# Attention main loop regrouped into double steps, with the whole side-work and FFN prefetch timetable rebuilt around it

A Trainium2 kernel in Tile, reviewed for correctness before it was run.

## The reference

~~~python
import numpy as np
import jax
import jax.numpy as jnp
def _softmax(x, axis=-1):
    return jax.nn.softmax(x, axis=axis)
def _gelu(x):
    return jax.nn.gelu(x, approximate=True)
def _silu(x):
    return jax.nn.silu(x)
def _sigmoid(x):
    return jax.nn.sigmoid(x)
def _layernorm(x, axis=-1, eps=1e-05):
    m = jnp.mean(x, axis=axis, keepdims=True)
    v = jnp.var(x, axis=axis, keepdims=True)
    return (x - m) / jnp.sqrt(v + eps)
def _scatter_add(tgt, idx, src, axis=0):
    return tgt.at[idx].add(src)
def _segment_sum(src, seg, n):
    return jax.ops.segment_sum(src, seg, n)
kernel_name = 'mk_seq_preln_d1_jaxref_r4_9ed6d1'
def setup_inputs(seed: int=0):
    np.random.seed(seed)
    _w = jnp.asarray
    def _L0_attn_setup():
        import jax, jax.numpy as jnp
        import numpy as np
        DIM = 256
        HEADS = 16
        DIM_HEAD = 64
        DIM_INNER = HEADS * DIM_HEAD
        def rms_norm(x, gamma):
            eps = 1e-12
            norm = jnp.maximum(jnp.linalg.norm(x, axis=-1, keepdims=True), eps)
            return x / norm * x.shape[-1] ** 0.5 * (gamma + 1.0)
        key = jax.random.key(seed)
        k1, k2, k3 = jax.random.split(key, 3)
        x = jax.random.normal(k1, (2, 512, DIM), dtype=jnp.float32)
        gamma = jnp.zeros((DIM,), dtype=jnp.float32)
        w_qkv = jax.random.normal(k2, (DIM, DIM_INNER * 3), dtype=jnp.float32) * DIM ** (-0.5)
        w_out = jax.random.normal(k3, (DIM_INNER, DIM), dtype=jnp.float32) * DIM_INNER ** (-0.5)
        return {'x': x, 'gamma': gamma, 'w_qkv': w_qkv, 'w_out': w_out}
    _L0_attn_in = _L0_attn_setup()
    def _L0_ffn_setup():
        import jax, jax.numpy as jnp
        import numpy as np
        NUM_EXPERTS = 8
        TOP_K = 2
        key = jax.random.key(seed)
        ks = jax.random.split(key, 4)
        B, S, H, F = (4, 1024, 256, 1024)
        x = jax.random.normal(ks[0], (B, S, H), dtype=jnp.float32)
        router_w = jax.random.normal(ks[1], (H, NUM_EXPERTS), dtype=jnp.float32) * 0.02
        w1 = jax.random.normal(ks[2], (H, F), dtype=jnp.float32) * 0.02
        b1 = jnp.zeros((F,), dtype=jnp.float32)
        w2 = jax.random.normal(ks[3], (F, H), dtype=jnp.float32) * 0.02
        b2 = jnp.zeros((H,), dtype=jnp.float32)
        return {'x': x, 'router_w': router_w, 'w1': w1, 'b1': b1, 'w2': w2, 'b2': b2}
    _L0_ffn_in = _L0_ffn_setup()
    _d = {'L0_attn_x': _L0_attn_in['x'], 'L0_attn_gamma': _L0_attn_in['gamma'], 'L0_attn_w_qkv': _L0_attn_in['w_qkv'], 'L0_attn_w_out': _L0_attn_in['w_out'], 'L0_ffn_router_w': _L0_ffn_in['router_w'], 'L0_ffn_w1': _L0_ffn_in['w1'], 'L0_ffn_b1': _L0_ffn_in['b1'], 'L0_ffn_w2': _L0_ffn_in['w2'], 'L0_ffn_b2': _L0_ffn_in['b2']}
    _x0 = _d['L0_attn_x']
    _d['L0_attn_x'] = jax.random.normal(jax.random.fold_in(jax.random.key(seed), 1), (8, 512, 256), dtype=_x0.dtype)
    del _x0
    return _d
def reference(L0_attn_x, L0_attn_gamma, L0_attn_w_qkv, L0_attn_w_out, L0_ffn_router_w, L0_ffn_w1, L0_ffn_b1, L0_ffn_w2, L0_ffn_b2):
    def _L0_attn_ref(x, gamma, w_qkv, w_out):
        import jax, jax.numpy as jnp
        import numpy as np
        DIM = 256
        HEADS = 16
        DIM_HEAD = 64
        DIM_INNER = HEADS * DIM_HEAD
        def rms_norm(x, gamma):
            eps = 1e-12
            norm = jnp.maximum(jnp.linalg.norm(x, axis=-1, keepdims=True), eps)
            return x / norm * x.shape[-1] ** 0.5 * (gamma + 1.0)
        b, n, _ = x.shape
        scale = DIM_HEAD ** (-0.5)
        xn = rms_norm(x, gamma)
        qkv = xn @ w_qkv
        qkv = qkv.reshape(b, n, 3, HEADS, DIM_HEAD)
        qkv = jnp.transpose(qkv, (2, 0, 3, 1, 4))
        q, k, v = (qkv[0], qkv[1], qkv[2])
        q = q * scale
        sim = jnp.einsum('bhid,bhjd->bhij', q, k)
        attn = jax.nn.softmax(sim, axis=-1)
        out = jnp.einsum('bhij,bhjd->bhid', attn, v)
        out = jnp.transpose(out, (0, 2, 1, 3)).reshape(b, n, DIM_INNER)
        return out @ w_out
    def _L0_ffn_ref(x, router_w, w1, b1, w2, b2):
        import jax, jax.numpy as jnp
        import numpy as np
        NUM_EXPERTS = 8
        TOP_K = 2
        B, S, H = x.shape
        xt = x.reshape(-1, H)
        router_logits = jnp.matmul(xt, router_w)
        router_probs = jax.nn.softmax(router_logits, axis=-1)
        top_k_probs, top_k_indices = jax.lax.top_k(router_probs, TOP_K)
        top_k_probs = top_k_probs / jnp.sum(top_k_probs, axis=-1, keepdims=True)
        one_hot = jax.nn.one_hot(top_k_indices, NUM_EXPERTS, dtype=xt.dtype)
        combine = jnp.einsum('tk,tke->te', top_k_probs, one_hot)
        expert_out = jnp.matmul(jax.nn.gelu(jnp.matmul(xt, w1) + b1), w2) + b2
        out = expert_out * jnp.sum(combine, axis=-1, keepdims=True)
        return out.reshape(B, S, H)
    x = L0_attn_x
    x = x + _L0_attn_ref(_layernorm(x, axis=-1), L0_attn_gamma, L0_attn_w_qkv, L0_attn_w_out)
    x = x + _L0_ffn_ref(_layernorm(x, axis=-1), L0_ffn_router_w, L0_ffn_w1, L0_ffn_b1, L0_ffn_w2, L0_ffn_b2)
    return x
_drawn_inputs = setup_inputs
def setup_inputs(seed=0):
    import zlib
    import numpy as np
    out = dict(_drawn_inputs(seed))
    spreads = {'L0_attn_gamma': (0.0, 0.416), 'L0_ffn_b1': (0.0, 0.1), 'L0_ffn_b2': (0.0, 0.1)}
    factors = {'L0_ffn_router_w': 8.0}
    for name, (base, spread) in spreads.items():
        noise = np.random.default_rng([zlib.crc32(name.encode()), seed]).standard_normal(out[name].shape)
        drawn = base * np.exp(spread * noise) if base else spread * noise
        out[name] = jnp.asarray(drawn.astype(out[name].dtype))
    for name, factor in factors.items():
        out[name] = (out[name] * factor).astype(out[name].dtype)
    return out
~~~

## The kernel before

This version passed the check below.

~~~python
from contextlib import ExitStack
from math import log
import concourse.bass as bass
import concourse.tile as tile
from concourse import mybir
from concourse.bass import ts
from concourse.masks import make_identity
from concourse._compat import with_exitstack
F32 = mybir.dt.float32
F32R = mybir.dt.float32r
F16 = mybir.dt.float16
U32 = mybir.dt.uint32
AF = mybir.ActivationFunctionType
ALU = mybir.AluOpType
AX = mybir.AxisListType
PSUM = bass.MemoryType.PSUM
DRAM = bass.MemoryType.DRAM
HEADS = 16
DH = 64
LN_EPS = 1e-5
NORM_EPS = 1e-12
P = 128
LAG = 4
RING = 2
VW = 130
WARM = 40
EARLY = 3
XB = 3
class Ordered:
    def __init__(self, tc, engine, on=False):
        self.tc, self.engine, self.on, self.last = tc, engine, on, None
    def __getattr__(self, name):
        method = getattr(self.engine, name)
        def issue(*args, **kw):
            i = method(*args, **kw)
            if self.on:
                if self.last is not None:
                    self.tc.add_manual_dep(
                        i.ins, self.last.name,
                        mybir.DependencyInfo(
                            mybir.DependencyClass.NoSync, mybir.DependencyReason.DATA
                        ),
                        reason="order",
                    )
            self.last = i.ins
            return i
        return issue
class Core:
    def __init__(self, tc):
        nc = tc.nc
        self.tensor = Ordered(tc, nc.tensor, True)
        self.vector, self.scalar = Ordered(tc, nc.vector), Ordered(tc, nc.scalar)
        self.gpsimd, self.sync = Ordered(tc, nc.gpsimd), Ordered(tc, nc.sync)
    def keep_order(self, on):
        for e in (self.vector, self.scalar, self.gpsimd, self.sync):
            e.on = on
@with_exitstack
def preln_block(
    ctx: ExitStack,
    tc: tile.TileContext,
    x: bass.AP,
    gamma: bass.AP,
    w_qkv: bass.AP,
    w_out: bass.AP,
    router_w: bass.AP,
    w1: bass.AP,
    b1: bass.AP,
    w2: bass.AP,
    b2: bass.AP,
    out: bass.AP,
):
    nc = Core(tc)
    nc.keep_order(True)
    B, S, D = x.shape
    INNER = HEADS * DH
    NE = router_w.shape[1]
    NF = w1.shape[1] // P
    NT = S // P
    NC = D // P
    NP = HEADS // 2
    NTA = B * NT
    const = ctx.enter_context(tc.tile_pool(name="const", bufs=1))
    stat = ctx.enter_context(tc.tile_pool(name="stat", bufs=1))
    tiny = ctx.enter_context(tc.tile_pool(name="tiny", bufs=3))
    stage = ctx.enter_context(tc.tile_pool(name="stage", bufs=6))
    dram = ctx.enter_context(tc.tile_pool(name="dram", bufs=1, space=DRAM))
    xr = x.rearrange("b (t p) d -> b p t d", p=P)
    outr = out.rearrange("b (t p) d -> b p t d", p=P)
    xs = {}
    def load_x(b, queues=(nc.sync,)):
        xs[b] = const.tile([P, NT, D], F32, tag="x", name=f"x{b}", bufs=XB)
        for i, q in enumerate(queues):
            rows = ts(i, NT // len(queues))
            q.dma_start(out=xs[b][:, rows, :], in_=xr[b][:, rows, :])
    def staged(name, src, eng, shape=(NC, 512)):
        t = stage.tile([P, *shape], F32, tag="stage", name=name)
        eng.dma_start(out=t, in_=src)
        return t
    wqkv_r = w_qkv.rearrange("(c p) f -> p c f", p=P)
    load_x(0, (nc.sync, nc.scalar))
    gam = const.tile([P, NC], F32, name="gam")
    nc.sync.dma_start(out=gam, in_=gamma.rearrange("(c p) -> p c", p=P))
    raw = {}
    for name, off, eng in (
        ("q0", 0, nc.scalar), ("k0", INNER, nc.sync), ("v0", 2 * INNER, nc.sync),
        ("v1", 2 * INNER + 512, nc.sync), ("q1", 512, nc.sync), ("k1", INNER + 512, nc.sync),
    ):
        raw[name] = staged(f"w_{name}", wqkv_r[:, :, off : off + 512], eng)
    for b in range(1, XB):
        load_x(b)
    w_r = const.tile([P, NC, NE], F32, name="w_r")
    b_1 = const.tile([P, NF], F32, name="b_1")
    b_2 = const.tile([P, D], F32, name="b_2")
    def load_small():
        nc.sync.dma_start(out=w_r, in_=router_w.rearrange("(c p) e -> p c e", p=P))
        nc.sync.dma_start(out=b_1, in_=b1.rearrange("(c p) -> p c", p=P))
        nc.sync.dma_start(out=b_2, in_=b2.partition_broadcast(P))
    ident = const.tile([P, P], F32, name="ident")
    make_identity(tc.nc, ident)
    halves = const.tile([P, 2, NT], F32, name="halves")
    nc.vector.memset(halves[:, 0, :], -0.5)
    nc.vector.memset(halves[:, 1, :], 0.5)
    ones = const.tile([P, P], F32R, name="ones")
    nc.vector.memset(ones.bitcast(F32), 1.0)
    gam1 = const.tile([P, NC], F32, name="gam1")
    first = const.tile([P, 1], F32, name="first")
    nc.scalar.activation(first, ones[:, 0:1].bitcast(F32), AF.Exp)
    wqk = [const.tile([P, NC, 2, INNER], F32R, tag=f"big{i}", name=f"wqk{i}") for i in range(2)]
    wr = const.tile([P, NC, 2 * NE], F32R, name="wr")
    def split(hi, lo, src, eng):
        nc.scalar.copy(hi, src)
        return lambda: eng.tensor_tensor(lo, src, hi.bitcast(F32), ALU.subtract)
    def part_qk(n, half, c):
        hi, lo = (w[:, c, "qk".index(n), ts(half, 512)] for w in wqk)
        return hi, lo, raw[f"{n}{half}"][:, c]
    x2d = [dram.tile([P, NT, D], F32, tag=f"x2_{b}", name=f"x2_{b}") for b in range(B)]
    yTd = [dram.tile([P, NC, 2, S], F32, tag=f"yT_{b}", name=f"yT_{b}") for b in range(B)]
    comb = stat.tile([P, B, NT], F32, name="comb")
    with ExitStack() as att:
        work = att.enter_context(tc.tile_pool(name="work", bufs=1))
        e_p = att.enter_context(tc.tile_pool(name="e", bufs=3))
        hl_p = att.enter_context(tc.tile_pool(name="hl", bufs=4))
        o_p = att.enter_context(tc.tile_pool(name="o", bufs=2))
        ps_s = att.enter_context(tc.tile_pool(name="ps_s", bufs=2, space=PSUM))
        ps_o = att.enter_context(tc.tile_pool(name="ps_o", bufs=1, space=PSUM))
        ps_m = att.enter_context(tc.tile_pool(name="ps_m", bufs=3, space=PSUM))
        QK = [
            [work.tile([P, 2, S], F32R, tag=f"{n}{r}", name=f"{n}{r}") for n in ("QT", "KT")]
            for r in range(RING)
        ]
        VT = [work.tile([P, HEADS, VW], F16, tag=f"VT{r}", name=f"VT{r}") for r in range(NT)]
        wv = [work.tile([P, NC, INNER], F32R, tag=f"wv{i}", name=f"wv{i}") for i in range(2)]
        wo = [work.tile([P, NP, D], F32R, tag=f"wo{i}", name=f"wo{i}") for i in range(2)]
        xnT, O, OT, po, hT = {}, {}, {}, {}, {}
        made = {}
        def done(*what):
            made[what] = made.get(what, 0) + 1
        def need(n, *what):
            assert made.get(what, 0) == n, (what, made.get(what))
        def bank(name):
            return ps_m.tile([P, S], F32, tag="pm", name=name)
        scales, wsq = {}, {}
        def square_wv(c, j):
            if j not in wsq:
                wsq[j] = stage.tile([P, NC, 512], F32R, tag="stage", name=f"wsq{j}")
            nc.scalar.activation(
                wsq[j][:, c, :], raw[f"v{j}"][:, c, :], AF.Square, scale=gam1[:, c : c + 1]
            )
        def sum_wv(j):
            pn = bank(f"pn{j}")
            for i in range(4):
                for c in range(NC):
                    nc.tensor.matmul(
                        pn[:, 2 * i : 2 * i + 2], wsq[j][:, c, ts(i, P)], ones[:, 0:2],
                        start=(c == 0 and i == 0), stop=(c == NC - 1), skip_group_check=True,
                    )
            return None, lambda: find_scales(j, pn[:, 0:8].rearrange("p (i two) -> p i two", two=2))
        def find_scales(j, pn):
            v = nc.vector
            n2 = stat.tile([P, 4], F32, name=f"n2_{j}")
            v.tensor_scalar(n2, pn[:, :, 0], 1e-30, 1e36, ALU.max, ALU.min)
            u = stat.tile([P, 4], U32, name=f"u_{j}")
            v.tensor_scalar(u, n2.bitcast(U32), 23, None, ALU.logical_shift_right)
            v.tensor_scalar(u, u, 3, None, ALU.add)
            v.tensor_scalar(u, u, 1, None, ALU.logical_shift_right)
            s = stat.tile([P, 4], U32, name=f"s_{j}")
            v.tensor_scalar(s, u, -1, 202, ALU.mult, ALU.add)
            si = stat.tile([P, 4], U32, name=f"si_{j}")
            v.tensor_scalar(si, u, 52, None, ALU.add)
            v.tensor_scalar(s, s, 23, None, ALU.logical_shift_left)
            v.tensor_scalar(si, si, 23, None, ALU.logical_shift_left)
            scales[j] = s.bitcast(F32), si.bitcast(F32)
        diag = {}
        def place_scales(j):
            diag[j] = stage.tile([P, 4, P], F32R, tag="stage", name=f"dg{j}")
            for i in range(4):
                nc.scalar.activation(
                    diag[j][:, i, :], ident, AF.Copy, scale=scales[j][0][:, i : i + 1]
                )
        def spread_scales(j):
            ps = bank(f"ps{j}")
            for i in range(4):
                nc.tensor.matmul(ps[:, ts(i, P)], ones, diag[j][:, i, :], start=True, stop=True)
            return None, lambda: [scale_wv(c, j, ps) for c in range(NC)]
        def scale_wv(c, j, ps):
            rv = raw[f"v{j}"][:, c, :]
            nc.vector.tensor_tensor(rv, rv, ps, ALU.mult)
            done("scaled", c, j)
        def split_qk1(n, c, eng):
            split(*part_qk(n, 1, c), eng)()
            done("wqk")
        def split_wv(c, j, eng):
            need(1, "scaled", c, j)
            cols = ts(j, 512)
            split(wv[0][:, c, cols], wv[1][:, c, cols], raw[f"v{j}"][:, c, :], eng)()
            done("wv", j)
        raw_o = {}
        def load_wo(j):
            wo_r = w_out.rearrange("(c p) d -> p c d", p=P)
            raw_o[j] = staged(f"w_o{j}", wo_r[:, ts(j, 4), :], nc.sync, (4, D))
        def split_wo(k):
            t = raw_o[k // 4][:, k % 4, :]
            nc.vector.tensor_scalar(t, t, scales[k // 4][1][:, k % 4 : k % 4 + 1], None, ALU.mult)
            split(wo[0][:, k, :], wo[1][:, k, :], t, nc.vector)()
            done("wo", k // 4)
        def split_wr():
            split(wr[:, :, 0:NE], wr[:, :, NE : 2 * NE], w_r, nc.vector)()
            done("wr")
        norm1, norm2 = {}, {}
        def new_norm(norm, b, tag):
            norm[b] = [tiny.tile([P, NT], F32, tag=f"{n}{tag}", name=n) for n in ("nm", "ssq")]
        def square(nm, ssq, xt, t):
            sq = e_p.tile([P, D], F32, tag="sq", name="sq", bufs=1)
            c = slice(t, t + 1)
            nc.scalar.activation(sq, xt[:, t, :], AF.Square, bias=nm[:, c], accum_out=ssq[:, c])
        def sums1(b, t):
            if b not in norm1:
                norm1[b] = [tiny.tile([P, NT, 2], F32, tag="mv", name="mv")]
            stats = tiny.tile([P, 6], F32, tag="stats", name="stats")
            nc.vector.bn_stats(stats, xs[b][:, t, :])
            nc.vector.bn_aggr(norm1[b][0][:, t, :], stats)
        def scale1(b):
            var = norm1[b][0][:, :, 1]
            t = tiny.tile([P, 2, NT], F32, tag="pow1", name="pow1")
            nc.vector.tensor_scalar_add(t[:, 0, :], var, LN_EPS)
            nc.vector.tensor_scalar(t[:, 1, :], var, float(D), 1e-30, ALU.mult, ALU.max)
            nc.gpsimd.tensor_tensor(t, t, halves, ALU.pow)
            norm1[b] += [None, t[:, 1, :], t[:, 0, :]]
        def scale1_rest(b):
            norm, rstd = norm1[b][2:]
            nc.vector.tensor_mul(norm, norm, rstd)
            nc.vector.tensor_scalar_max(norm, norm, NORM_EPS)
            nc.vector.reciprocal(norm, norm)
            nc.vector.scalar_tensor_tensor(norm, rstd, float(D) ** 0.5, norm, ALU.mult, ALU.mult)
        xn = {}
        def normalize(norm, b, t, tag):
            if t == 0:
                xn[tag, b] = work.tile([P, NT, D], F32, tag="xn", name=f"{tag}{b}")
            nm, _, sc = norm[b][:3]
            done("xn", tag, b)
            c = slice(t, t + 1)
            mean, op = (nm[:, t, 0:1], ALU.subtract) if tag == "x" else (nm[:, c], ALU.add)
            nc.vector.tensor_scalar(
                xn[tag, b][:, t, :], xs[b][:, t, :], mean, sc[:, c], op, ALU.mult
            )
        def transpose_x(b, c):
            if c == 0:
                xnT[b] = work.tile([P, NC, 2, S], F32R, tag="xnT", bufs=2, name=f"xnT{b}")
            pt = bank("pt")
            need(NT, "xn", "x", b)
            for t in range(NT):
                nc.tensor.transpose(pt[:, ts(t, P)], xn["x", b][:, t, ts(c, P)], ident)
            g = gam1[:, c : c + 1]
            hi, lo = xnT[b][:, c, 0, :], xnT[b][:, c, 1, :]
            return (
                lambda: nc.scalar.activation(hi, pt, AF.Copy, scale=g),
                lambda: (
                    nc.vector.scalar_tensor_tensor(
                        lo, pt, g, hi.bitcast(F32), ALU.mult, ALU.subtract
                    ),
                    done("xnT", b),
                ),
            )
        PARTS = ((0, 0), (1, 0), (0, 1))
        def make_v(b, t, j):
            pm = bank("pv")
            need(NC, "xnT", b)
            need(NC, "wv", j)
            assert b == 0 or made.get(("pv", b - 1), 0) >= 16 * (j + 1)
            k = 0
            for c in range(NC):
                for i, m in PARTS:
                    nc.tensor.matmul(
                        pm, xnT[b][:, c, i, ts(t, P)], wv[m][:, c, ts(j, 512)],
                        start=(k == 0), stop=(k == 3 * NC - 1),
                    )
                    k += 1
            vt = VT[t][:, 8 * j : 8 * j + 8, :]
            src = pm.rearrange("p (h e) -> p h e", e=DH)
            return (
                lambda: nc.scalar.copy(vt[:, :, 0:DH], src),
                lambda: (
                    nc.vector.tensor_tensor(
                        vt[:, :, DH + 2 : VW], src, vt[:, :, 0:DH], ALU.subtract
                    ),
                    done("v", b, j),
                ),
            )
        def project_qk(pair, n):
            b, p = divmod(pair, NP)
            need(NC, "xnT", b)
            if p >= NP // 2:
                need(2 * NC, "wqk")
            pm = bank("pqk")
            for k in range(3 * NC):
                c, (i, m) = k // 3, PARTS[k % 3]
                nc.tensor.matmul(
                    pm, wqk[m][:, c, n, ts(p, P)], xnT[b][:, c, i, :],
                    start=(k == 0), stop=(k == 3 * NC - 1),
                )
            dst = QK[pair % RING][n]
            hi, lo, scale = dst[:, 0, :], dst[:, 1, :], (DH**-0.5, 1.0)[n]
            return (
                lambda: nc.scalar.activation(hi, pm, AF.Copy, scale=scale),
                lambda: (
                    nc.vector.scalar_tensor_tensor(
                        lo, pm, scale, hi.bitcast(F32), ALU.mult, ALU.subtract
                    ),
                    done("qk", pair),
                ),
            )
        def scores(n):
            pair, t = divmod(n, NT)
            need(2, "qk", pair)
            q, k = QK[pair % RING]
            ps = ps_s.tile([P, 2, S], F32, tag="ps", name="ps")
            for j, (i, m) in enumerate(PARTS):
                for h in range(2):
                    r = ts(h, DH)
                    nc.tensor.matmul(
                        ps[:, h, :], q[r, i, ts(t, P)], k[r, m, :], start=(j == 0), stop=(j == 2)
                    )
            mx = tiny.tile([P, 2], F32, tag="mx", name="mx", bufs=4)
            e = e_p.tile([P, 2, S], F32, tag="e", name="e")
            hl = hl_p.tile([P, 2, 2, S], F16, tag="hl", name="hl")
            hT[n] = hl_p.tile([P, 2, 2, NT, P], F16, tag="hT", name="hT")
            def top():
                nc.vector.tensor_reduce(mx, ps, AX.X, ALU.max, negate=True)
            def exp():
                for h in range(2):
                    nc.scalar.activation(e[:, h, :], ps[:, h, :], AF.Exp, bias=mx[:, h : h + 1])
            def parts():
                nc.scalar.copy(hl[:, 0], e)
                for h in range(2):
                    nc.gpsimd.tensor_tensor(hl[:, 1, h], e[:, h, :], hl[:, 0, h], ALU.subtract)
                nc.sync.dma_start(
                    out=hT[n].rearrange("p i h c q -> p (i h c) q"),
                    in_=hl.rearrange("p i h s -> p (i h s)"),
                    transpose=True,
                )
            return top, exp, parts
        def weigh(n):
            pair, t = divmod(n, NT)
            b, p = divmod(pair, NP)
            need(NT, "v", b, p // 4)
            done("pv", b)
            if t % 2 == 0:
                po[n // 2] = ps_o.tile([P, 2, 2, DH + 1], F32, tag="po", name="po")
            dst, a = po[n // 2][:, t % 2], hT.pop(n)
            for h in range(2):
                for c in range(NT):
                    v = VT[c][:, 2 * p + h, :]
                    for i, w, m in ((0, v[:, 0 : DH + 1], DH + 1), (0, v[:, DH + 2 : VW], DH),
                                    (1, v[:, 0 : DH + 1], DH + 1)):
                        nc.tensor.matmul(
                            dst[:, h, 0:m], a[:, i, h, c, :], w,
                            start=(t % 2 == 0 and h == 0 and c == 0 and i == 0 and m == DH + 1),
                            stop=(t % 2 == 1 and h == 1 and c == NT - 1 and i == 1),
                            skip_group_check=True,
                        )
        def divide(k):
            pair, t = k // 2, k % 2 * 2
            rden = tiny.tile([P, 2, 2, 1], F32, tag="rden", name="rden")
            nc.vector.reciprocal(rden, po[k][:, :, :, DH : DH + 1])
            if t == 0:
                O[pair] = o_p.tile([P, NT, 2, DH], F32, tag="O", name=f"O{pair}")
            nc.vector.tensor_tensor(
                O[pair][:, t : t + 2], po.pop(k)[:, :, :, 0:DH],
                rden.to_broadcast([P, 2, 2, DH]), ALU.mult,
            )
            done("O", pair)
        def transpose_o(pair):
            need(2, "O", pair)
            pt = bank("pot")
            o = O.pop(pair).rearrange("p t h d -> p t (h d)")
            for t in range(NT):
                nc.tensor.transpose(pt[:, ts(t, P)], o[:, t, :], ident)
            OT[pair] = stage.tile([P, 2, S], F32R, tag="stage", name=f"OT{pair}")
            hi, lo = OT[pair][:, 0, :], OT[pair][:, 1, :]
            return (
                lambda: nc.scalar.copy(hi, pt),
                lambda: (
                    nc.vector.tensor_tensor(lo, pt, hi.bitcast(F32), ALU.subtract),
                    done("o", pair // 4),
                ),
            )
        def project(b, half, t):
            pm = bank("pp")
            need(NP // 2, "o", 2 * b + half)
            need(NP // 2, "wo", half)
            k = 0
            for p in range(half * NP // 2, (half + 1) * NP // 2):
                o = OT[b * NP + p]
                for i, m in PARTS:
                    nc.tensor.matmul(
                        pm[:, :D], o[:, i, ts(t, P)], wo[m][:, p, :],
                        start=(k == 0), stop=(k == 3 * NP // 2 - 1),
                    )
                    k += 1
            xt = xs[b][:, t, :]
            if half == 0:
                return None, lambda: nc.vector.tensor_tensor(xt, pm[:, :D], xt, ALU.add)
            if t == 0:
                new_norm(norm2, b, 2)
            nm = norm2[b][0][:, t : t + 1]
            def add():
                nc.vector.scalar_tensor_tensor(
                    xt, pm[:, :D], 1.0, xt, ALU.mult, ALU.add, accum_out=nm
                )
                nc.vector.tensor_scalar_mul(nm, nm, -1.0 / D)
                if t == NT - 1:
                    nc.gpsimd.dma_start(out=x2d[b], in_=xs[b])
            return None, add
        def square2(b, t):
            square(*norm2[b][:2], xs[b], t)
        def scale2(b):
            t = tiny.tile([P, NT], F32, tag="pow2", name="pow2")
            nc.vector.tensor_scalar(t, norm2[b][1], 1.0 / D, LN_EPS, ALU.mult, ALU.add)
            nc.gpsimd.tensor_tensor(t, t, halves[:, 0, :], ALU.pow)
            norm2[b].append(t)
        yTs, lgT = {}, {}
        def transpose_y(b, c):
            py = bank("py")
            need(NT, "xn", "y", b)
            for t in range(NT):
                nc.tensor.transpose(py[:, ts(t, P)], xn["y", b][:, t, ts(c, P)], ident)
            yT = stage.tile([P, 2, S], F32R, tag="stage", name=f"yT{b}_{c}")
            yTs[b, c] = yT
            hi, lo = yT[:, 0, :], yT[:, 1, :]
            def high():
                nc.scalar.copy(hi, py)
            def low():
                nc.vector.tensor_tensor(lo, py, hi.bitcast(F32), ALU.subtract)
                done("yT", b)
                nc.gpsimd.dma_start(out=yTd[b][:, c], in_=yT.bitcast(F32))
            return high, low
        def router_logits(b):
            pl = bank("pl")
            need(NC, "yT", b)
            need(1, "wr")
            for c in range(NC):
                yT = yTs.pop((b, c))
                nc.tensor.matmul(
                    pl[0 : 2 * NE, :], wr[:, c, :], yT[:, 0, :],
                    start=(c == 0), stop=False, skip_group_check=True,
                )
                nc.tensor.matmul(
                    pl[0:NE, :], wr[:, c, 0:NE], yT[:, 1, :],
                    start=False, stop=(c == NC - 1), skip_group_check=True,
                )
            lgT[b] = e_p.tile([2 * NE, S], F32, tag="sq", name="lgT", bufs=1)
            return lambda: nc.scalar.copy(lgT[b], pl[0 : 2 * NE, :]), None
        def transpose_logits(b):
            pr = bank("pr")
            for t in range(NT):
                nc.tensor.transpose(
                    pr[:, ts(t, 2 * NE)], lgT[b][:, ts(t, P)], ident[0 : 2 * NE, 0 : 2 * NE]
                )
            lg = tiny.tile([P, NT, 2 * NE], F32, tag="lg", name="lg")
            lgs[b] = lg
            return None, lambda: nc.vector.tensor_copy(lg, pr[:, 0 : NT * 2 * NE])
        lgs = {}
        def route(b):
            prob = tiny.tile([P, NT, NE], F32, tag="prob", name="prob")
            one = tiny.tile([P, NT, 1], F32, tag="one", name="one")
            best = tiny.tile([P, NT, 8], F32, tag="best", name="best")
            tops, v = best[:, :, 0:2], nc.vector
            ones8 = one.to_broadcast([P, NT, NE])
            def best_of(t):
                v.max(best[:, t, :], prob[:, t, :])
            return [
                lambda: v.tensor_tensor(
                    prob, lgs[b][:, :, 0:NE], lgs[b][:, :, NE : 2 * NE], ALU.add
                ),
                lambda: v.tensor_reduce(one, prob, AX.X, ALU.max),
                lambda: v.tensor_tensor(prob, prob, ones8, ALU.subtract),
                lambda: nc.scalar.activation(prob, prob, AF.Exp),
                lambda: v.tensor_reduce(one, prob, AX.X, ALU.add),
                lambda: v.reciprocal(one, one),
                lambda: v.tensor_tensor(prob, prob, ones8, ALU.mult),
                lambda: [best_of(t) for t in range(NT)],
                lambda: v.tensor_reduce(one, tops, AX.X, ALU.add),
                lambda: v.reciprocal(one, one),
                lambda: v.tensor_tensor(tops, tops, one.to_broadcast([P, NT, 2]), ALU.mult),
                lambda: v.tensor_reduce(comb[:, b, :], tops, AX.X, ALU.add),
            ]
        routes = {}
        def route_step(b, k):
            if k == 0:
                routes[b] = route(b)
            routes[b][k]()
        def both(fn, *args):
            for part in fn(*args):
                if part is not None:
                    part()
        cold = e_p.tile([P, 256], F16, tag="sq", name="cold", bufs=1)
        nc.gpsimd.memset(cold, 0.0)
        warm = bank("warm")
        for i in range(WARM):
            nc.tensor.matmul(warm[:, 0:256], cold[:, 0:P], cold, start=True, stop=True)
        for r in range(NT):
            nc.gpsimd.memset(VT[r][:, :, DH : DH + 2], 1.0)
        for t in range(NT):
            sums1(0, t)
        nc.vector.tensor_scalar_add(gam1, gam, 1.0)
        scale1(0)
        lows = [split(*part_qk("q", 0, c), nc.vector) for c in range(NC)]
        lows += [split(*part_qk("k", 0, c), nc.gpsimd) for c in range(NC)]
        for low in lows:
            low()
        scale1_rest(0)
        for t in range(NT):
            normalize(norm1, 0, t, "x")
        for c in range(NC):
            square_wv(c, 0)
        parts = [transpose_x(0, c) for c in range(NC)]
        for high, _ in parts:
            high()
        for _, low in parts:
            low()
        _, scales0 = sum_wv(0)
        for n in range(2):
            both(project_qk, 0, n)
        scales0()
        place_scales(0)
        NS = B * NP * NT
        units = {}
        def at(step, pos, fn, *args):
            units.setdefault((step, pos), []).append((fn, args))
        at(0, "b", spread_scales, 0)
        for c in range(NC):
            at(1, "d", split_wv, c, 0, (nc.vector, nc.gpsimd)[c])
            at(2, "d", square_wv, c, 1)
            at(6, "d", split_qk1, "q", c, nc.vector)
            at(7, "d", split_qk1, "k", c, (nc.vector, nc.gpsimd)[c])
            at(8, "d", split_wv, c, 1, (nc.vector, nc.gpsimd)[c])
        at(3, "b", sum_wv, 1)
        at(5, "d", place_scales, 1)
        at(6, "b", spread_scales, 1)
        at(6, "d", load_small)
        for j in range(2):
            at(10 + 2 * j, "d", load_wo, j)
        at(9, "d", split_wr)
        for k in range(NP):
            at(13 + k, "d", split_wo, k)
        for b in range(B):
            s0 = 32 * b
            for p in range(NP):
                at(s0 + 4 * p - 4, "a", project_qk, b * NP + p, 0)
                at(s0 + 4 * p - 3, "a", project_qk, b * NP + p, 1)
                if (b, p) != (B - 1, NP - 1):
                    at(s0 + 4 * p + LAG + 5, "b", transpose_o, b * NP + p)
            for t in range(NT):
                at(s0 + (23, 26, 27, 34)[t], "a", project, b, 0, t)
                step, pos = ((3, "b"), (6, "a"), (15, "a"), (18, "a"))[t]
                at(s0 + step if b else (10, 11, 14, 15)[t], pos, make_v, b, t, 1)
                step, pos = ((-13, "b"), (-10, "a"), (-2, "a"), (-1, "a"))[t]
                at(s0 + step if b else (2, 2, 3, 3)[t], pos, make_v, b, t, 0)
            if b + 1 < B:
                for t in range(NT):
                    at(s0 + (39, 42, 43, 46)[t], "a", project, b, 1, t)
                    at(s0 + (40, 43, 44, 47)[t], "d", square2, b, t)
                    at(s0 + 49 + t // 2, "d", normalize, norm2, b, t, "y")
                    at(s0 + 4 + t, "d", sums1, b + 1, t)
                    at(s0 + 9 + t // 2, "d", normalize, norm1, b + 1, t, "x")
                at(s0 + 48, "d", scale2, b)
                if b + XB < B:
                    at(s0 + 52, "d", load_x, b + XB)
                for c in range(NC):
                    at(s0 + 52 + c, "b", transpose_y, b, c)
                    at(s0 + 12 + c, "b", transpose_x, b + 1, c)
                at(s0 + 56, "b", router_logits, b)
                at(s0 + 58, "b", transpose_logits, b)
                for k in range(12):
                    at(s0 + 59 + k // 2, "d", route_step, b, k)
                at(s0 + 8, "d", scale1, b + 1)
                at(s0 + 8, "d", scale1_rest, b + 1)
        for step in (-4, -3):
            del units[step, "a"]
        def run(step, pos):
            later = []
            for fn, args in units.pop((step, pos), []):
                parts = fn(*args)
                if parts and pos != "d":
                    later.append(parts)
            return later
        def finish(later):
            for parts in later:
                for part in parts:
                    if part is not None:
                        part()
        yT, x2, hs, res, ffn_w, ffn_raw, wide = {}, {}, {}, {}, {}, {}, {}
        def load_w(n, j):
            if n not in ffn_w:
                shape = [P, 2, NC, NF * P] if n == 1 else [P, 2, NF, D]
                ffn_w[n] = const.tile(shape, F32R, tag=f"big{n - 1}", name=f"w{n}s")
            if n == 1:
                if j == 0:
                    ffn_raw[n] = work.tile([P, 2, NC, 512], F32, tag="xnT", bufs=2, name="w_1")
                t = ffn_raw[n][:, j]
                src = w1.rearrange("(c p) f -> p c f", p=P)[:, :, ts(j, 512)]
            else:
                pool, tag = ((const, "x"), (work, "xn"))[j]
                bufs = {"bufs": XB} if j == 0 else {}
                t = pool.tile([P, NT, D], F32, tag=tag, name=f"w_2{j}", **bufs)
                src = w2.rearrange("(c p) d -> p c d", p=P)[:, ts(j, 4), :]
            nc.sync.dma_start(out=t, in_=src)
            ffn_raw[n, j] = t
        def split_w(n, j, i):
            w, t = ffn_w[n], ffn_raw[n, j]
            if n == 1:
                split(w[:, 0, i, ts(j, 512)], w[:, 1, i, ts(j, 512)], t[:, i, :], nc.vector)()
            else:
                r, q = slice(4 * j + 2 * i, 4 * j + 2 * i + 2), slice(2 * i, 2 * i + 2)
                split(w[:, 0, r, :], w[:, 1, r, :], t[:, q, :], nc.vector)()
        def load_y(b):
            yT[b] = []
            both_c = work.tile([P, NC, 2, S], F32R, tag="xnT", bufs=2, name=f"y_{b}")
            for c in range(NC):
                t = both_c[:, c]
                nc.sync.dma_start(out=t.bitcast(F32), in_=yTd[b][:, c])
                yT[b].append(t)
        def load_x2(b):
            x2[b] = hl_p.tile([P, NT, D], F32, tag="hl", name=f"x2s_{b}")
            nc.sync.dma_start(out=x2[b], in_=x2d[b])
        def expand(b, f):
            if f < NT and b % 2 == 0:
                if f % 2 == 0:
                    wide[b, f // 2] = work.tile(
                        [P, 2, 2, S], F32R, tag=f"wv{f // 2}", name=f"h{b}_{f}"
                    )
                t = wide[b, f // 2][:, f % 2]
            elif f < NT:
                t = work.tile([P, 2, S], F32R, tag=f"VT{f}", name=f"h{b}_{f}")
            elif b % 2:
                t = hl_p.tile([P, 2, S], F32R, tag="hT", name=f"h{b}_{f}")
            else:
                tag = f"{('QT', 'KT')[f % 2]}{(f - NT) // 2}"
                t = work.tile([P, 2, S], F32R, tag=tag, name=f"h{b}_{f}")
            hs[b, f] = t[:, 0, :], t[:, 1, :]
            ph = ps_s.tile([P, 2, S], F32, tag="ps", name="ph")[:, 0, :]
            k = 0
            for c in range(NC):
                for i, m in PARTS:
                    nc.tensor.matmul(
                        ph, ffn_w[1][:, m, c, ts(f, P)], yT[b][c][:, i, :],
                        start=(k == 0), stop=(k == 3 * NC - 1),
                    )
                    k += 1
            h = e_p.tile([P, S], F32, tag="e", name="h")
            hi, lo = hs[b, f]
            def gelu():
                for dst in (h, hi):
                    nc.scalar.activation(dst, ph, AF.Gelu_apprx_tanh, bias=b_1[:, f : f + 1])
            return gelu, lambda: nc.vector.tensor_tensor(lo, h, hi.bitcast(F32), ALU.subtract)
        def contract(b, t):
            if t == 0:
                res[b] = hl_p.tile([P, NT, D], F32, tag="hl", name=f"res{b}")
            pf = bank("pf")
            k = 0
            for f in range(NF):
                for i, m in PARTS:
                    nc.tensor.matmul(
                        pf[:, :D], hs[b, f][i][:, ts(t, P)], ffn_w[2][:, m, f, :],
                        start=(k == 0), stop=(k == 3 * NF - 1),
                    )
                    k += 1
            r = res[b][:, t, :]
            nc.vector.tensor_tensor(r, pf[:, :D], b_2, ALU.add)
            nc.vector.scalar_tensor_tensor(
                r, r, comb[:, b, t : t + 1], x2[b][:, t, :], ALU.mult, ALU.add
            )
            nc.sync.dma_start(out=outr[b][:, t, :], in_=r)
        for j in range(2):
            at(NS - 12, "d", load_w, 1, j)
            at(NS - 10, "d", load_w, 2, j)
        for n in (1, 2):
            for j in range(2):
                for i in range(2):
                    at(NS - 5 + 2 * j + i + 2 * (n - 1), "d", split_w, n, j, i)
        at(NS - 2, "d", load_y, 0)
        for f in range(EARLY):
            at(NS + f, "b", expand, 0, f)
        lows = []
        def take_lows():
            for low in lows:
                low()
            lows.clear()
        def take_highs(groups):
            for high, low in groups:
                if high is not None:
                    high()
                if low is not None:
                    lows.append(low)
        for n in range(NS + LAG + 1):
            if n < NS:
                top, exp, parts = scores(n)
                top()
            take_lows()
            groups = run(n, "a")
            if n < NS:
                exp()
                parts()
            if 0 <= n - LAG < NS:
                weigh(n - LAG)
            groups += run(n, "b")
            if 0 <= n - LAG < NS and n % 2:
                divide((n - LAG) // 2)
            take_highs(groups)
            run(n, "d")
        take_lows()
        for n in range(NS + LAG + 1, NS + 40):
            for pos in "abd":
                finish(run(n, pos))
        b = B - 1
        tail = []
        for t in range(NT):
            tail += [(both, project, b, 1, t), None]
        tail += [(square2, b, t) for t in range(NT)] + [(scale2, b), None, None]
        tail += [(normalize, norm2, b, t, "y") for t in range(NT)] + [None, None]
        for c in range(NC):
            tail += [(both, transpose_y, b, c), None]
        tail += [(both, router_logits, b), None, None, (both, transpose_logits, b), None]
        tail += [(route_step, b, k) for k in range(12)]
        nc.scalar.activation(first, ones[:, 0:1].bitcast(F32), AF.Gelu_apprx_tanh)
        later = expand(0, EARLY)
        both(transpose_o, B * NP - 1)
        finish([later])
        def step(fn, *args):
            fn(*args)
            if tail:
                item = tail.pop(0)
                if item is not None:
                    item[0](*item[1:])
        for bb in range(B + 1):
            for k in range(NT):
                for f in (2 * k, 2 * k + 1) if bb < B else ():
                    if bb or f > EARLY:
                        step(both, expand, bb, f)
                if bb > 0:
                    step(contract, bb - 1, k)
                if bb < B and k == 0:
                    load_x2(bb)
                if bb + 1 < B and k == 1:
                    load_y(bb + 1)
        assert not units, units
_INS = [
    "L0_attn_x", "L0_attn_gamma", "L0_attn_w_qkv", "L0_attn_w_out", "L0_ffn_router_w",
    "L0_ffn_w1", "L0_ffn_b1", "L0_ffn_w2", "L0_ffn_b2",
]
_OUTS = [((8, 512, 256), "float32")]
def kernel(**inputs):
    import numpy as _np
    import concourse.bacc as _bacc
    import concourse.tile as _tile
    from concourse import mybir as _mybir
    from concourse.bass_utils import run_bass_kernel_spmd as _run
    nc = _bacc.Bacc("TRN2", target_bir_lowering=False, num_devices=1)
    arrays, args = {}, []
    for name in _INS:
        a = _np.ascontiguousarray(inputs[name])
        arrays[f"in_{name}_dram"] = a
        args.append(
            nc.dram_tensor(
                f"in_{name}_dram", a.shape, _mybir.dt.from_np(a.dtype), kind="ExternalInput"
            ).ap()
        )
    for i, (shape, dtype) in enumerate(_OUTS):
        dt = _mybir.dt.from_np(_np.dtype(dtype))
        args.append(nc.dram_tensor(f"out_{i}_dram", shape, dt, kind="ExternalOutput").ap())
    with _tile.TileContext(nc, schedule_with_timeline_sim=True) as tc:
        preln_block(tc, *args)
    r = _run(nc, [arrays], core_ids=[0])
    got = tuple(r.results[0][f"out_{i}_dram"] for i in range(len(_OUTS)))
    return got[0]
~~~

## The change

The attention loop now handles two score tiles per trip, so both score groups, both row maxima and both exponentials are issued together. The two matching `weigh` calls run back to back, followed by one `divide`. `parts` is split into `high` and `low`, and in the new loop evacuations of projection banks go between the exponentials and the fp16 split. All side work (weight splits, projections, norms, transposes, routing, FFN weight loads) is re-timed on the halved step count to keep TensorE dense.

~~~diff
--- before.py
+++ after.py
@@ -348,18 +348,19 @@
                 nc.vector.tensor_reduce(mx, ps, AX.X, ALU.max, negate=True)
             def exp():
                 for h in range(2):
                     nc.scalar.activation(e[:, h, :], ps[:, h, :], AF.Exp, bias=mx[:, h : h + 1])
-            def parts():
+            def high():
                 nc.scalar.copy(hl[:, 0], e)
+            def low():
                 for h in range(2):
                     nc.gpsimd.tensor_tensor(hl[:, 1, h], e[:, h, :], hl[:, 0, h], ALU.subtract)
                 nc.sync.dma_start(
                     out=hT[n].rearrange("p i h c q -> p (i h c) q"),
                     in_=hl.rearrange("p i h s -> p (i h s)"),
                     transpose=True,
                 )
-            return top, exp, parts
+            return top, exp, high, low
         def weigh(n):
             pair, t = divmod(n, NT)
             b, p = divmod(pair, NP)
             need(NT, "v", b, p // 4)
@@ -546,58 +547,56 @@
         NS = B * NP * NT
         units = {}
         def at(step, pos, fn, *args):
             units.setdefault((step, pos), []).append((fn, args))
-        at(0, "b", spread_scales, 0)
+        at(0, "a", spread_scales, 0)
         for c in range(NC):
-            at(1, "d", split_wv, c, 0, (nc.vector, nc.gpsimd)[c])
-            at(2, "d", square_wv, c, 1)
-            at(6, "d", split_qk1, "q", c, nc.vector)
-            at(7, "d", split_qk1, "k", c, (nc.vector, nc.gpsimd)[c])
-            at(8, "d", split_wv, c, 1, (nc.vector, nc.gpsimd)[c])
-        at(3, "b", sum_wv, 1)
-        at(5, "d", place_scales, 1)
-        at(6, "b", spread_scales, 1)
-        at(6, "d", load_small)
+            at(0, "d", split_wv, c, 0, (nc.vector, nc.gpsimd)[c])
+            at(1, "d", square_wv, c, 1)
+            at(3, "d", split_qk1, "q", c, nc.vector)
+            at(3, "d", split_qk1, "k", c, (nc.vector, nc.gpsimd)[c])
+            at(4, "d", split_wv, c, 1, (nc.vector, nc.gpsimd)[c])
+        at(2, "b", sum_wv, 1)
+        at(3, "d", place_scales, 1)
+        at(4, "a", spread_scales, 1)
+        at(3, "d", load_small)
         for j in range(2):
-            at(10 + 2 * j, "d", load_wo, j)
-        at(9, "d", split_wr)
+            at(5 + j, "d", load_wo, j)
+        at(4, "d", split_wr)
         for k in range(NP):
-            at(13 + k, "d", split_wo, k)
+            at(7 + k // 2, "d", split_wo, k)
         for b in range(B):
-            s0 = 32 * b
+            s0 = 16 * b
             for p in range(NP):
-                at(s0 + 4 * p - 4, "a", project_qk, b * NP + p, 0)
-                at(s0 + 4 * p - 3, "a", project_qk, b * NP + p, 1)
+                at(s0 + 2 * p - 2, "a", project_qk, b * NP + p, 0)
+                at(s0 + 2 * p - 2, "a", project_qk, b * NP + p, 1)
                 if (b, p) != (B - 1, NP - 1):
-                    at(s0 + 4 * p + LAG + 5, "b", transpose_o, b * NP + p)
+                    at(s0 + 2 * p + 4, "b", transpose_o, b * NP + p)
             for t in range(NT):
-                at(s0 + (23, 26, 27, 34)[t], "a", project, b, 0, t)
-                step, pos = ((3, "b"), (6, "a"), (15, "a"), (18, "a"))[t]
-                at(s0 + step if b else (10, 11, 14, 15)[t], pos, make_v, b, t, 1)
-                step, pos = ((-13, "b"), (-10, "a"), (-2, "a"), (-1, "a"))[t]
-                at(s0 + step if b else (2, 2, 3, 3)[t], pos, make_v, b, t, 0)
+                at(s0 + (13, 13, 15, 15)[t], "a", project, b, 0, t)
+                at(s0 + (3, 3, 9, 9)[t] if b else (5, 5, 7, 9)[t], "a", make_v, b, t, 1)
+                at(s0 + (-5, -5, 1, 1)[t] if b else 1, "a", make_v, b, t, 0)
             if b + 1 < B:
                 for t in range(NT):
-                    at(s0 + (39, 42, 43, 46)[t], "a", project, b, 1, t)
-                    at(s0 + (40, 43, 44, 47)[t], "d", square2, b, t)
-                    at(s0 + 49 + t // 2, "d", normalize, norm2, b, t, "y")
-                    at(s0 + 4 + t, "d", sums1, b + 1, t)
-                    at(s0 + 9 + t // 2, "d", normalize, norm1, b + 1, t, "x")
-                at(s0 + 48, "d", scale2, b)
+                    at(s0 + (21, 21, 23, 23)[t], "a", project, b, 1, t)
+                    at(s0 + 21 + t, "d", square2, b, t)
+                    at(s0 + 2 + t // 2, "d", sums1, b + 1, t)
+                    at(s0 + 5, "d", normalize, norm1, b + 1, t, "x")
+                at(s0 + 25, "d", scale2, b)
+                for t in range(NT):
+                    at(s0 + 25 + t // 2, "d", normalize, norm2, b, t, "y")
                 if b + XB < B:
-                    at(s0 + 52, "d", load_x, b + XB)
+                    at(s0 + 30, "d", load_x, b + XB)
                 for c in range(NC):
-                    at(s0 + 52 + c, "b", transpose_y, b, c)
-                    at(s0 + 12 + c, "b", transpose_x, b + 1, c)
-                at(s0 + 56, "b", router_logits, b)
-                at(s0 + 58, "b", transpose_logits, b)
+                    at(s0 + 31 + 2 * c, "b", transpose_y, b, c)
+                    at(s0 + 7 + 2 * c, "b", transpose_x, b + 1, c)
+                at(s0 + 35, "b", router_logits, b)
+                at(s0 + 37, "b", transpose_logits, b)
                 for k in range(12):
-                    at(s0 + 59 + k // 2, "d", route_step, b, k)
-                at(s0 + 8, "d", scale1, b + 1)
-                at(s0 + 8, "d", scale1_rest, b + 1)
-        for step in (-4, -3):
-            del units[step, "a"]
+                    at(s0 + 38 + k // 4, "d", route_step, b, k)
+                at(s0 + 4, "d", scale1, b + 1)
+                at(s0 + 4, "d", scale1_rest, b + 1)
+        del units[-2, "a"]
         def run(step, pos):
             later = []
             for fn, args in units.pop((step, pos), []):
                 parts = fn(*args)
@@ -690,18 +689,19 @@
             nc.vector.scalar_tensor_tensor(
                 r, r, comb[:, b, t : t + 1], x2[b][:, t, :], ALU.mult, ALU.add
             )
             nc.sync.dma_start(out=outr[b][:, t, :], in_=r)
+        ND = NS // 2
         for j in range(2):
-            at(NS - 12, "d", load_w, 1, j)
-            at(NS - 10, "d", load_w, 2, j)
+            at(ND - 6, "d", load_w, 1, j)
+            at(ND - 5, "d", load_w, 2, j)
         for n in (1, 2):
             for j in range(2):
                 for i in range(2):
-                    at(NS - 5 + 2 * j + i + 2 * (n - 1), "d", split_w, n, j, i)
-        at(NS - 2, "d", load_y, 0)
+                    at(ND - 2 + j + (n - 1), "d", split_w, n, j, i)
+        at(ND - 1, "d", load_y, 0)
         for f in range(EARLY):
-            at(NS + f, "b", expand, 0, f)
+            at(ND + f // 2, "b", expand, 0, f)
         lows = []
         def take_lows():
             for low in lows:
                 low()
@@ -711,28 +711,32 @@
                 if high is not None:
                     high()
                 if low is not None:
                     lows.append(low)
-        for n in range(NS + LAG + 1):
-            if n < NS:
-                top, exp, parts = scores(n)
+        for d in range(ND + LAG // 2 + 1):
+            steps = [scores(n) for n in (2 * d, 2 * d + 1)] if d < ND else []
+            for top, _, _, _ in steps:
                 top()
             take_lows()
-            groups = run(n, "a")
-            if n < NS:
+            groups = run(d, "a")
+            for _, exp, _, _ in steps:
                 exp()
-                parts()
-            if 0 <= n - LAG < NS:
-                weigh(n - LAG)
-            groups += run(n, "b")
-            if 0 <= n - LAG < NS and n % 2:
-                divide((n - LAG) // 2)
             take_highs(groups)
-            run(n, "d")
+            take_lows()
+            for _, _, high, low in steps:
+                high()
+                low()
+            w = 2 * d - LAG
+            if 0 <= w < NS:
+                weigh(w)
+                weigh(w + 1)
+                divide(w // 2)
+            take_highs(run(d, "b"))
+            run(d, "d")
         take_lows()
-        for n in range(NS + LAG + 1, NS + 40):
+        for d in range(ND + LAG // 2 + 1, ND + 30):
             for pos in "abd":
-                finish(run(n, pos))
+                finish(run(d, pos))
         b = B - 1
         tail = []
         for t in range(NT):
             tail += [(both, project, b, 1, t), None]
~~~

## The check

The check is the build for the chip, then a run in the instruction-level simulator with its race detector on. The run must end, and the outputs must be finite and agree with the reference within bounds. The ways it can end:

A. it passes
B. a data race: two accesses to the same memory (SBUF, PSUM or DRAM) that nothing orders, a PSUM bank conflict among them
C. a semaphore race: a wait that different increments can meet, or an increment or clear that is not ordered with a wait and can change what the wait sees
D. deadlock or hang: instructions wait on each other for ever, whether the build finds the cycle, the simulator stops, or the run times out
E. NaN or inf turns up in an output or on the way
F. wrong values: finite, but they differ from the reference by more than the check allows
G. a read of memory that was never written or still holds another tile's data, or an access out of bounds
H. the build refuses the kernel: no space, an operand or instruction that the hardware rules do not allow, or a check of the builder such as low-precision accumulation
I. the chip stops the program with an error

## The review, before the run

Numbers used: B=8, NP=8, NT=4, NS=256, ND=128, 16 double steps per batch. `nc.keep_order(True)` makes every queue issue in code order, sync included. A wait for a tile slot on one queue therefore holds back everything written later on that queue.

**Checked and found safe**
- Score PSUM: two `ps` tiles per step in two slots, freed by that step's `top` and `exp`. PSUM is 4 + 1 + 3 banks.
- `ps_m` at "a": step 1 issues four `make_v` groups into three banks. The fourth waits for the first group's low. That low needs only the exponentials and the first high, so there is no cycle.
- `ps_m` at "b": lows are deferred past the next `top`, so more than three groups would lock. Timetabled "b" work is one bank per step: `sum_wv` on step 2, `transpose_o` on even steps from 4, the other transposes and the router on odd ones. `expand` uses `ps_s`.
- QK ring: pair P is written at 2P-2. Scores of pair P-2 end at 2P-3.
- VT: `make_v(b,·,0)` starts at 16b-5, after the old first half is weighed at 16b-7. `make_v(b,·,1)` starts at 16b+3, after the last weigh at 16b+1. The `pv` assert agrees.
- `hT`: four slots. Tile 2d needs `weigh(2d-4)`, which sits on PE in the same step and does not depend on the new DMA.
- `stage`: the peak is six, either six OT tiles at 8H+14, or four OT plus two yT at 8H+18. Both fit.
- `need` asserts: qk, O, o, wo, wqk, v, xnT, xn, yT and wr all hold at the new steps. The unit list empties, since the last unit is 136 and the drain runs to 157.
- `big0`/`big1`: last `project_qk` is at 124, first `split_w` at 126. `xnT`: slots are free for `w_1` at 122 and `y_0` at 127.
- `x` tag: `w_20` at 123 takes the slot xs[5] left at 106.
- `sq`: `lgT` lives from 35b to 37b, and the next `square2` is at 37d.
- Numerics: formulas and the three-part products are unchanged.

**Least trusted: the single `xn` slot at the FFN prefetch**

`work` has `bufs=1`, and three users share tag "xn": normalized x, normalized y, and the second half of w2 through `pool, tag = ((const, "x"), (work, "xn"))[j]`.

In steady state it fits. x(b+2) is last read by `transpose_x` at 16b+25 "b", and y(b) is first written at 16b+25 "d". y(b) is last read at 16b+33, and x(b+3) is written at 16b+37.

The end does not fit. For b=6, s0=96:
- `normalize(... "y")` fills `xn` at 121 and 122.
- `at(s0 + 31 + 2 * c, "b", transpose_y, b, c)` reads it at 127 and 129.
- `at(ND - 5, "d", load_w, 2, j)` issues the `w_21` load into the same slot at 123.

That load is `nc.sync.dma_start(out=t, in_=src)`. It cannot start until the transposes at 129 release y6.

Behind it on the ordered sync queue are the `hT` transposing DMAs of steps 124 to 127, tiles 248 to 255. `weigh(248)` at step 126 reads `hT[248]`. On the ordered PE queue that weigh precedes both `transpose_y(6, ·)` calls.

The circle is: `w_21` load → y6 release → `transpose_y(6,1)` → `weigh(248)` → `hT[248]` DMA → `w_21` load. Nothing outside it can break it, because the slot is single and both queues are pinned.

In the earlier timetable, `transpose_y(6, ·)` ran at 244 and 245 and the load came at 246 "d", so the slot was already free. The new times delay the transposes past the load.

No assert looks at slot occupancy, so tracing completes. The scheduler should then find that it cannot place the load, before any simulation.

Chances: A 4%, B 1%, C 0.5%, D 91%, E 0.5%, F 1%, G 0.5%, H 1%, I 0.5%.

Forecast: D

## The result

The version deadlocked.

~~~text
DeadlockException: Deadlock detected!
Tile w_21_14985 (needed by I-14986, InstDMACopy from kernel.py::35) is waiting for a slot of tag 'xn' of pool 'work' (bufs=1); all of that tag's slots are held by y6_14770.
Tile hl_15227 (needed by I-15246, InstTensorCopy from kernel.py::35) is waiting for a slot of tag 'hl' (without tag= or offset=, a tile's tag is its name) of pool 'hl' (bufs=4); all of that tag's slots are held by hl_14996, hl_15007, hl_15110, hl_15121.
If the tiles on a line above must be live at the same time, raise bufs= for their tag or give some of them another tag.
  line 795, in kernel: with _tile.TileContext(nc, schedule_with_timeline_sim=True) as tc:
~~~

## The repair

A later version passed the same check. Against the failing version:

~~~diff
--- before.py
+++ after.py
@@ -693,11 +693,11 @@
         ND = NS // 2
         for j in range(2):
             at(ND - 6, "d", load_w, 1, j)
-            at(ND - 5, "d", load_w, 2, j)
+            at(ND - 5 + 6 * j, "d", load_w, 2, j)
         for n in (1, 2):
             for j in range(2):
                 for i in range(2):
-                    at(ND - 2 + j + (n - 1), "d", split_w, n, j, i)
+                    at(ND - 2 + j + (n - 1) * (1 + j), "d", split_w, n, j, i)
         at(ND - 1, "d", load_y, 0)
         for f in range(EARLY):
             at(ND + f // 2, "b", expand, 0, f)
~~~

## Which parts matter

Each of these was run through the same check:

- only the part of the repair at lines 700 to 700 (from `at(ND - 2 + j + (n - 1), "d", split_w, n, j, i)`) of the failing version: deadlocked, as before

## Why

**The fault.** Pool `work` has `bufs=1`, so tag "xn" has one slot. In `normalize` it holds normalized x and y. In `load_w(2, 1)` it holds half of w2, through `pool, tag = ((const, "x"), (work, "xn"))[j]`.

For b=6, s0 is 96, and ND is 128. In code order:

1. `at(s0 + 25 + t // 2, "d", normalize, norm2, b, t, "y")` writes y6 on trips 121 and 122.
2. `at(ND - 5, "d", load_w, 2, j)` issues the `w_21` load on trip 123, on sync.
3. On trip 124, `low()` issues the transposing DMAs for `hT[248]` and `hT[249]`, also on sync.
4. On trip 126, `weigh(w)` with w = 2·126 − 4 = 248 reads `hT[248]` on PE.
5. `at(s0 + 31 + 2 * c, "b", transpose_y, b, c)` reads y6 on PE on trips 127 and 129.

The load (2) needs y6's slot, which is released only after the last transpose (5). `Ordered` chains every instruction issued through it to the one issued before it on that engine. So (5) cannot pass `weigh(248)` on PE, and the `hT[248]` DMA cannot pass the load on sync. `weigh(248)` needs that DMA, so the circle closes.

**The message.** Line one is this cycle: `w_21_14985` waits, `y6_14770` holds. Line two is its consequence. Counting on from the load, I-14986, `scores(248)` makes one `ps` tile, six matmuls, `mx` and `e`, and then `hl` as 14996. Eleven numbers later comes tile 249's, 15007.

Trip 125 gives 15110 and 15121, again eleven apart, and trip 126 starts with 15227, tile 252. From there the second score group, two `top` and four `exp` instructions lead to I-15246, the `nc.scalar.copy(hl[:, 0], e)` of tile 252. All four `hl` slots belong to tiles 248 to 251, whose DMAs sit behind the `w_21` load. So `hl` is not the tag that is too small.

**How the change made it.** Earlier, `transpose_y(6, ·)` ran on steps 244 and 245 and the load came on 246. The load's step was halved to 123. The transposes went to 127 and 129, later than half. The load thus crossed in front of the last readers of its slot.

**The repair.** `at(ND - 5 + 6 * j, "d", load_w, 2, j)` leaves j=0 at 123 and moves j=1 to 129 "d". On that trip "b" runs before "d", so `transpose_y(6, 1)` is already written. The load now waits only for earlier instructions. That is a cure of the ordering, not a silencing.

The `split_w` line changes only n=2, j=1, from trip 128 to 129. Alone it deadlocked as before, so it does not break the cycle. It is still needed: without it `split_w` would look up `ffn_raw[n, j]` on 128, before the load creates the entry, and tracing should stop on the missing key. That is read from the code, not run. On 129 the load was registered first, so it precedes the split.

**Not settled.** The load line alone was not run. Nor was a second "xn" slot, which the tool's hint suggests and which should also break the cycle; whether it fits in SBUF is not shown. More `hl` slots (not run) should not help, since PE would still stop at `weigh(248)`.

## On a chip

The program never got past the build, so nothing reached a chip. If these orders and slot waits were emitted as they stand, the sync and PE queues would wait on each other for ever; the Trainium skill's page "Debugging Trainium Hangs" lists an unsatisfiable set of dependencies or semaphore waits as a cause of kernel hangs. Beyond that, this rests on the code.

## The review in hindsight

The review was right, in both the letter and the place. The deciding step was to count the "xn" users at the end of the run and not only in steady state: "The end does not fit." It put y6's writes at 121 and 122, its last reads at 127 and 129 and the load at 123.

It then did not stop at a late slot. It closed the circle with the two pinned queues: "`w_21` load → y6 release → `transpose_y(6,1)` → `weigh(248)` → `hT[248]` DMA → `w_21` load." The tool's first line names exactly that waiter and holder. Comparing the old steps 244 to 246 showed why the earlier version was safe.

It did not mention the second stall the tool prints, the `hl` slots filling behind the same load. That follows from the same cycle and does not change the finding.

## What to carry to other kernels

When a timetable is rescaled, recompute for every single-slot tag the last read of the old tile and the first write of the next, and do it in the end phase too, where a prefetch may borrow a tag that steady-state users still hold. A load that is written before the last reader of its slot can deadlock once queues are pinned to code order, because everything behind it on that queue waits as well. In a message with several waiters, look for the one whose holder is freed only by later code; a full tag elsewhere may be only the backlog.
